# A change to a kernel

A Trainium2 kernel in raw Bass. Each change is traced through the code before it is run; then its result is given, and at the end why.

## The inputs

From the reference program:

~~~python
kernel_name = 'mk_conv_seq_d2_conv_nchw512_r2_a267be'
~~~

The reference program's inputs, by name, type and shape:

~~~text
x: float32 [8, 256, 32, 32]
L0_conv_gamma: float32 [256]
L0_conv_beta: float32 [256]
L0_conv_w_qkv: float32 [768, 256]
L0_conv_b_qkv: float32 [768]
L0_conv_w_proj: float32 [256, 256]
L0_conv_b_proj: float32 [256]
L1_conv_gn_w: float32 [256]
L1_conv_gn_b: float32 [256]
L1_conv_qkv_w: float32 [768, 256]
L1_conv_proj_w: float32 [256, 256]
L1_conv_proj_b: float32 [256]
~~~

## The kernel

This version passes the check below.

~~~python
from contextlib import ExitStack
import numpy as np
import concourse.bass as bass
from concourse import mybir
F32 = mybir.dt.float32
F32R = mybir.dt.float32r
ALU = mybir.AluOpType
ACT = mybir.ActivationFunctionType
AX = mybir.AxisListType
LAYERS, B, C, S = 2, 8, 256, 1024
HEADS, GROUPS = 8, 32
EPS = 1e-5
HD = C // HEADS
SCALE = float(HD) ** -0.5
P = 128
CT = C // P
HG = HEADS // CT
NT = S // P
HALF = 512
NH = S // HALF
BLOCKS = LAYERS * B
SLOTS = BLOCKS * CT
UNITS = NH * NT * HG
KROWS = 3 * HD
MROW = KROWS
POOLED = 7
POOLED_END = (6, 6, 4)
QUARTERS = 2 * NH
STAGE_DMAS = 2 * 3
ROW_DMAS = 16 * (NT // NH)
RING = 3
TILES = 6
MAX_GROUP = HG * NH
LEAD = 8
AHEAD = NT * HG + LEAD
LATER = 1
PV_AT = 3
PV_TILES = 2
DENSE_AT = (6, 9)
SUMS_AT = 19
SUMS_AT_END = 11
ROWS_AT = 7
START_PARTS = (0, 2, 1, 3)
V_AT, QK_AT = (1, 3, 5, 7), (1, 3)
V_OUT_AFTER, LOW_AFTER = (3, 5), (7, 11, 15, 19)
BUSY = 3, 12
STATS_AT = (37, 39, 42, 44)
GN_AT = 6
NORMALISE_AT = (13, 17, 25, 29)
LOOP_FROM, LOOP_SLOTS = 1, 4
LOOPS = (SLOTS - 4) // LOOP_SLOTS
HALVES = NH * SLOTS
END = HALVES - len(POOLED_END)
def pooled_in(half):
    return POOLED if half < END else POOLED_END[half - END]
def added(half, k):
    return sum(pooled_in(h) - 1 for h in range(half)) + k
def summed_at(half):
    hf = half % NH
    return half // NH + hf, (SUMS_AT if half < END else SUMS_AT_END) + (1 - hf) * UNITS // NH
class Slot:
    def __init__(self, n, j, phase):
        self.n, self.j = n, j
        self.g = phase % 2
        self.qk = phase % 2
        self.v = (phase // 2) % 2
        self.phase = phase
def plain(n):
    return Slot(n, n // 2, n % 4)
def looped(i, k):
    return Slot(LOOP_SLOTS * i + LOOP_FROM + k, 2 * i + (LOOP_FROM + k) // 2, (LOOP_FROM + k) % 4)
def write_slots(slot):
    for n in range(SLOTS):
        slot(plain(n), first=n == 0, has_next=n + 1 < SLOTS, has_second=n + 2 < SLOTS, has_third=n + 3 < SLOTS)
def max_unit_at(n, u):
    w = AHEAD + u
    return (n, w) if w < UNITS else (n + 1, w - UNITS)
def row_at(slot_n, u):
    e = (AHEAD + u) // MAX_GROUP
    return NT * slot_n + e
def max_ring():
    order = [("max", w) for w in range(AHEAD)]
    for n in range(SLOTS):
        for u in range(UNITS):
            w = UNITS * n + AHEAD + u
            if w < UNITS * SLOTS:
                order.append(("max", w))
            order += [("sums", half) for half in range(max(0, NH * n - 1), NH * n + NH) if summed_at(half) == (n, u)]
    order.append(("sums", HALVES - 1))
    return order
MAX_RING = max_ring()
MAX_PLACE = {use: place for place, use in enumerate(MAX_RING)}
def maxima_to(w):
    return w + 1 - AHEAD
def rows_to(row):
    return row + 1 - AHEAD // MAX_GROUP
def dense_at(u, later=0):
    v = u - later - DENSE_AT[0]
    step, part = divmod(v, 2 * HG)
    if part not in (0, DENSE_AT[1] - DENSE_AT[0]):
        return None, None
    return step, int(part > 0)
def attention_layers(nc, x, w_qkv, w_proj, pars, bias_v, bias_proj, group_in, out):
    nc.disable_value_cache = True
    ctx = ExitStack()
    with ctx:
        def sb(name, shape, dt=F32):
            return ctx.enter_context(nc.sbuf_tensor(name, shape, dt))
        def bank(name):
            return ctx.enter_context(nc.psum_tensor(name, [P, HALF], F32))
        def sem(name):
            return ctx.enter_context(nc.semaphore(name))
        between = nc.dram_tensor("between", [B, CT, P, S], F32).ap()
        wq = sb("wq", [P, CT, 3 * C])
        wp = sb("wp", [P, CT, C])
        bv = sb("bv", [P, HALF])
        par = sb("par", [P, 2, 8])
        bp = sb("bp", [P, CT])
        group = sb("group", [P, P])
        ones = sb("ones", [P, HD])
        eps = sb("eps", [P, CT])
        neg_half = sb("neg_half", [P, CT])
        xn = [sb(f"xn{b}", [P, CT, S]) for b in range(2)]
        stats = sb("stats", [P, CT, NH, 6])
        mv = sb("mv", [P, CT, QUARTERS, 2])
        sq4 = sb("sq4", [P, CT, QUARTERS])
        channel_mv = sb("channel_mv", [P, CT, 2])
        inv_count = sb("inv_count", [P, CT, QUARTERS])
        sq = sb("sq", [P, CT])
        gm = sb("gm", [P, CT, 2])
        var = sb("var", [P, CT])
        rstd = sb("rstd", [P, CT])
        gn_a = sb("gn_a", [P, CT])
        gn_c = sb("gn_c", [P, CT])
        stage = {w: sb("stage_" + w, [P, S], F32R) for w in ("qh", "ql", "kh", "kl")}
        qs = [sb(f"qs{b}", [P, HG, S], F32R) for b in range(2)]
        ks = [sb(f"ks{b}", [P, HG, S], F32R) for b in range(2)]
        v = [sb(f"v{b}", [P, NT, C]) for b in range(2)]
        pt = [sb(f"pt{b}", [P, HG, HALF]) for b in range(TILES)]
        acc = [sb(f"acc{b}", [P, HG, HALF]) for b in range(NH)]
        raw_max = sb("raw_max", [P, 2, NT // NH, NH])
        neg_max = sb("neg_max", [P, HG, NT // NH], F32R)
        raw = sb("raw", [P, HALF])
        turned = sb("turned", [P, HALF])
        rden = sb("rden", [P, HALF // HD])
        att = sb("att", [P, CT, S])
        res = sb("res", [P, CT * NH, HALF])
        ps_s = ctx.enter_context(nc.psum_tensor("ps_s", [P, 2 * RING * HALF], F32))
        def score_bank(b):
            return ps_s[:, b * HALF:(b + 1) * HALF]
        ps_m = [score_bank(b) for b in range(RING)]
        ps_t = [score_bank(b) for b in (4, 5, 3)]
        ps_v = bank("ps_v")
        ps_d = bank("ps_d")
        loaded = sem("constants_loaded")
        weights = sem("weights_loaded")
        wproj_loaded = sem("wproj_loaded")
        x_loaded = sem("x_loaded")
        res_loaded = sem("res_loaded")
        stored = sem("stored")
        staged = [sem(f"staged_head{h}") for h in range(HG)]
        constants_set = sem("constants_set")
        ones_row_set = sem("ones_row_set")
        bn_done = sem("bn_done")
        mv_done = sem("mv_done")
        mv_summed = sem("mv_summed")
        gm_ready = sem("gm_ready")
        gm_done = sem("gm_done")
        gn_step = sem("gn_step")
        xn_done = sem("xn_done")
        qk_ready = sem("qk_ready")
        qkh_done = sem("qkh_done")
        qkl_done = sem("qkl_done")
        v_ready = sem("v_ready")
        v_done = sem("v_done")
        proj_ready = sem("proj_ready")
        proj_done = sem("proj_done")
        sm_ready = sem("sm_ready")
        max_done = sem("max_done")
        wide_done = sem("wide_done")
        neg_done = sem("neg_done")
        row_loaded = [sem(f"row_loaded_head{h}") for h in range(HG)]
        st_ready = sem("st_ready")
        exp_done = sem("exp_done")
        pv_done = sem("pv_done")
        pool_added = sem("pool_added")
        last_tile_added = sem("last_tile_added")
        sum_ready = sem("sum_ready")
        raw_done = sem("raw_done")
        divide_step = sem("divide_step")
        norm_done = sem("norm_done")
        start_banks = [ps_d] + ps_m
        last_bank = ps_m[(MAX_PLACE["sums", HALVES - 1] + 1) % RING]
        def tile_of(half, t):
            return pt[(NT * half + t) % TILES]
        block = ctx.enter_context(nc.Block())
        @block.sync
        def _(sp):
            def load_block(layer, src, image, parity):
                for ct in range(CT):
                    sp.dma_start(xn[parity][:, ct, :], src[image, ct]).then_inc(x_loaded, 16)
                sp.dma_start(par[:, parity, :], pars[layer]).then_inc(x_loaded, 16)
            def load_weights(layer):
                sp.dma_start(wq[:, :, :], w_qkv[layer]).then_inc(weights, 16)
                sp.dma_start(bv[:, :], bias_v[layer]).then_inc(weights, 16)
            def load_residual(layer, src, image):
                for ct in range(CT):
                    sp.dma_start(res[:, NH * ct:NH * ct + NH, :],
                                 src[image, ct].rearrange("p (h s) -> p h s", h=NH)).then_inc(res_loaded, 16)
                sp.dma_start(bp[:, :], bias_proj[layer]).then_inc(res_loaded, 16)
            def store_piece(dst, j, image, piece):
                sp.wait_ge(proj_done, CT * NH * j + piece + 1)
                h, ct = piece // CT, piece % CT
                sp.dma_start(dst[image, ct][:, h * HALF:(h + 1) * HALF],
                             res[:, NH * ct + h, :]).then_inc(stored, 16)
            def stage_head(n, b, h):
                if h == 0:
                    sp.wait_ge(qkl_done, 4 * n + 4)
                for dst, parts in ((ks[b], ("kh", "kl", "kh")), (qs[b], ("qh", "qh", "ql"))):
                    for r, part in enumerate(parts):
                        sp.dma_start(dst[HD * r:HD * (r + 1), h, :].bitcast(F32),
                                     stage[part][HD * h:HD * (h + 1), :].bitcast(F32)).then_inc(staged[h], 16)
            def load_row(row, b, e):
                hf, h = e // HG, e % HG
                if row < AHEAD // MAX_GROUP:
                    sp.wait_ge(wide_done, NT // NH * (row + 1))
                else:
                    sp.wait_ge(neg_done, rows_to(row))
                for t in range(NT // NH):
                    c = hf * HALF + t * P
                    sp.dma_start(qs[b][MROW:MROW + 1, h, c:c + P].bitcast(F32), neg_max[:, h, t:t + 1].bitcast(F32),
                                 allow_slow_non_contiguous=True).then_inc(row_loaded[h], 16)
            def slot_row(s, u, has_next=True):
                e = row_at(0, u)
                if e < NT:
                    load_row(row_at(s.n, u), s.qk, e)
                elif has_next:
                    load_row(row_at(s.n, u), 1 - s.qk, e - NT)
            load_block(0, x, 0, 0)
            sp.dma_start(group[:, :], group_in).then_inc(loaded, 16)
            load_weights(0)
            sp.wait_ge(x_loaded, 48)
            load_block(0, x, 1, 1)
            sp.dma_start(wp[:, :, :], w_proj[0]).then_inc(wproj_loaded, 16)
            def stage_queries(h):
                for r, part in enumerate(("qh", "qh", "ql")):
                    sp.dma_start(qs[0][HD * r:HD * (r + 1), h, :].bitcast(F32),
                                 stage[part][HD * h:HD * (h + 1), :].bitcast(F32)).then_inc(staged[h], 16)
            def stage_keys(h, rows):
                for r in rows:
                    part = ("kh", "kl", "kh")[r]
                    sp.dma_start(ks[0][HD * r:HD * (r + 1), h, :].bitcast(F32),
                                 stage[part][HD * h:HD * (h + 1), :].bitcast(F32)).then_inc(staged[h], 16)
            sp.wait_ge(qkl_done, NH)
            stage_queries(0)
            sp.wait_ge(qkl_done, 2 * NH)
            stage_keys(0, (0, 1))
            stage_queries(1)
            stage_queries(2)
            stage_queries(3)
            stage_keys(3, (0, 1, 2))
            for e in range(AHEAD // MAX_GROUP):
                load_row(e, 0, e)
            def slot(s, next_layer=None, dsrc=None, ddst=None, done_layer=None, has_next=True):
                if has_next and not (isinstance(s.n, int) and s.n == 0):
                    sp.wait_ge(st_ready, UNITS * s.n)
                for u in range(0, UNITS, MAX_GROUP):
                    if has_next and u < HG * MAX_GROUP:
                        stage_head(s.n + 1, 1 - s.qk, u // MAX_GROUP)
                    slot_row(s, u + ROWS_AT, has_next)
                    piece = u // MAX_GROUP
                    if s.g == 1 and piece == LOAD_AT and next_layer is not None:
                        sp.wait_ge(qkl_done, 4 * (2 * s.j + 2))
                        load_block(next_layer, x if next_layer == 0 else between, s.j + 2 - B * next_layer, s.v)
                    if s.g == 1 and piece == RESIDUAL_AT:
                        if not (isinstance(s.j, int) and s.j == 0):
                            sp.wait_ge(stored, 16 * CT * NH * s.j)
                        load_residual(done_layer, dsrc, s.j - B * done_layer)
                    if s.g == 0 and ddst is not None and piece < CT * NH:
                        store_piece(ddst, s.j - 1, s.j - 1 - B * done_layer, piece)
            def body(i, next_layer, done_layer):
                dsrc, ddst = (x, between) if done_layer == 0 else (between, out)
                for k in range(LOOP_SLOTS):
                    s = looped(i, k)
                    if isinstance(i, int) and s.n == 2 * B - 2:
                        sp.wait_ge(qk_ready, 4 * 2 * B)
                        sp.wait_ge(v_done, 4 * B)
                        load_weights(1)
                    slot(s, next_layer, dsrc, ddst, done_layer)
                    if isinstance(i, int) and s.g == 0 and s.j == B:
                        sp.dma_start(wp[:, :, :], w_proj[1]).then_inc(wproj_loaded, 16)
            slot(plain(0))
            turn = B // 2 - 1
            body(0, 0, 0)
            for i in range(1, turn):
                body(i, 0, 0)
            body(turn, 1, 0)
            for i in range(turn + 1, LOOPS):
                body(i, 1, 1)
            for n in range(LOOP_FROM + LOOPS * LOOP_SLOTS, SLOTS):
                slot(plain(n), None, between, out, 1, n + 1 < SLOTS)
            for piece in range(CT * NH):
                store_piece(out, BLOCKS - 1, B - 1, piece)
            sp.wait_ge(stored, 16 * CT * NH * BLOCKS)
        @block.tensor
        def _(pe):
            def scores_t(s, u, has_third):
                hf, t, h = u // (NT * HG), u // HG % NT, u % HG
                if UNITS * s.n + u >= RING:
                    pe.wait_ge(exp_done, UNITS * s.n + u - RING + 1)
                else:
                    pe.wait_ge(wide_done, AHEAD // 2 - (0 if u == 2 else 2))
                if t == 0:
                    pe.wait_ge(row_loaded[h], ROW_DMAS * (NH * s.n + hf + 1))
                pe.matmul(ps_t[(UNITS * s.n + u) % RING][:, :], ks[s.qk][0:KROWS + 1, h, t * P:(t + 1) * P],
                          qs[s.qk][0:KROWS + 1, h, hf * HALF:(hf + 1) * HALF],
                          start=True, stop=True).then_inc(st_ready, 1)
            def max_bank_free(place):
                if place >= RING:
                    kind, number = MAX_RING[place - RING]
                    if kind == "max" and number < AHEAD:
                        pe.wait_ge(wide_done, number // 2 + 1)
                    elif kind == "max":
                        pe.wait_ge(max_done, maxima_to(number))
                    else:
                        pe.wait_ge(norm_done, number + 1)
            def scores_for_max(slot_n, slot_qk, u):
                n, w = max_unit_at(slot_n, u)
                b = slot_qk if w >= AHEAD else 1 - slot_qk
                hf, h, t, kf = w // (NT * HG), w // MAX_GROUP % HG, w // NH % (NT // NH), w % NH
                if w % MAX_GROUP == 0 and hf == 0:
                    pe.wait_ge(staged[h], 16 * STAGE_DMAS * (n + 1))
                place = MAX_PLACE["max", UNITS * n + w]
                max_bank_free(place)
                c = hf * HALF + t * P
                pe.matmul(ps_m[place % RING][:, :], qs[b][0:KROWS, h, c:c + P],
                          ks[b][0:KROWS, h, kf * HALF:(kf + 1) * HALF],
                          start=True, stop=True).then_inc(sm_ready, 1)
            def weighted_values(s, hf, t):
                half = NH * s.n + hf
                pe.wait_ge(exp_done, HG * (NT * half + t + 1))
                if t == 0:
                    if isinstance(half, int) and half == 0:
                        pe.wait_ge(qkl_done, 4 + 3)
                    else:
                        pe.wait_ge(raw_done, half)
                    if hf == 0:
                        pe.wait_ge(v_done, 4 * s.j + 4)
                        if s.g == 0 and 0 < s.n < SLOTS - 2:
                            pe.wait_ge(gm_done, s.j + 2)
                for h in range(HG):
                    c = (s.g * HG + h) * HD
                    mm = pe.matmul(ps_v[HD * h:HD * (h + 1), :], v[s.v][:, t, c:c + HD],
                                   tile_of(half, t)[:, h, :], start=(t == 0), stop=(t == NT - 1))
                mm.then_inc(pv_done, 1)
            def sums(half, tiles, first=True, last=True):
                place = MAX_PLACE["sums", half]
                if first:
                    max_bank_free(place)
                for k, t in enumerate(tiles):
                    if t == ALL_BUT_LAST:
                        pe.wait_ge(last_tile_added, 16 * (half + 1))
                    elif t == POOLED_TILES:
                        pe.wait_ge(pool_added, added(half, pooled_in(half) - 1))
                    else:
                        pe.wait_ge(exp_done, HG * (NT * half + t + 1))
                    tile = acc[half % NH] if t < 0 else tile_of(half, t)
                    for h in range(HG):
                        mm = pe.matmul(ps_m[place % RING][HD * h:HD * (h + 1), :], ones[:, :], tile[:, h, :],
                                       start=first and k == 0, stop=last and k == len(tiles) - 1)
                if last:
                    mm.then_inc(sum_ready, 1)
            def project_qk(g, parity, r, kt, bank=ps_d):
                which, hf = r // NH, r % NH
                c = which * C + g * P
                mm = pe.matmul(bank[:, :], wq[:, kt, c:c + P], xn[parity][:, kt, hf * HALF:(hf + 1) * HALF],
                               start=(kt == 0), stop=(kt == CT - 1))
                if kt == CT - 1:
                    mm.then_inc(qk_ready, 1)
            def project_v(parity, r, t, bank=ps_d):
                for kt in range(CT):
                    mm = pe.matmul(bank[:, t * C:(t + 1) * C], xn[parity][:, kt, (2 * r + t) * P:(2 * r + t + 1) * P],
                                   wq[:, kt, 2 * C:3 * C], start=(kt == 0), stop=(kt == CT - 1))
                if t == 1:
                    mm.then_inc(v_ready, 1)
            def project_out(piece, kt, bank=ps_d):
                hf, ct = piece // CT, piece % CT
                mm = pe.matmul(bank[:, :], wp[:, kt, ct * P:(ct + 1) * P],
                               att[:, kt, hf * HALF:(hf + 1) * HALF], start=(kt == 0), stop=(kt == CT - 1))
                if kt == CT - 1:
                    mm.then_inc(proj_ready, 1)
            def group_stats(j, bank):
                pe.wait_ge(mv_summed, j + 1)
                mm = pe.matmul(bank[:, 0:2 * CT], group[:, :], channel_mv[:, :, :], start=True, stop=True)
                mm.then_inc(gm_ready, 1)
            def dense(s, u, first, has_next, has_second):
                step, part = dense_at(u)
                if step is None:
                    return
                if step < 0:
                    if has_next and not first:
                        project_qk(1 - s.g, s.v if s.g == 0 else 1 - s.v, 3, part)
                    return
                r = step % 4
                if step < 4:
                    if s.g == 0 and not first:
                        if part == 0:
                            if r == 0:
                                pe.wait_ge(qkl_done, 4 * (s.n + 1) + 4)
                            else:
                                pe.wait_ge(proj_done, 4 * (s.j - 1) + r)
                            pe.wait_ge(norm_done, NH * s.n - 1 + r // CT)
                            if r == 0 and s.j == B + 1:
                                pe.wait_ge(wproj_loaded, 32)
                        project_out(r, part)
                    if s.g == 1 and has_second:
                        if part == 0:
                            if r == 0:
                                pe.wait_ge(qkl_done, 4 * (s.n + 1) + 4)
                            else:
                                pe.wait_ge(v_done, 4 * (s.j + 1) + r)
                        project_v(1 - s.v, r, part)
                elif has_second:
                    if part == 0:
                        if r:
                            pe.wait_ge(qkl_done, 4 * (s.n + 2) + r)
                        elif s.g == 1:
                            pe.wait_ge(v_done, 4 * (s.j + 1) + 4)
                        else:
                            pe.wait_ge(xn_done, CT * NH * (s.j + 2))
                            if s.n == 2 * B - 2:
                                pe.wait_ge(weights, 64)
                            if not first:
                                pe.wait_ge(proj_done, 4 * s.j)
                    project_qk(s.g, 1 - s.v, r, part)
                elif not has_next and LAST_OUT <= step < LAST_OUT + CT:
                    piece = step - LAST_OUT
                    if part == 0:
                        pe.wait_ge(proj_done, 4 * s.j + piece)
                        pe.wait_ge(norm_done, NH * s.n + 1)
                    project_out(piece, part)
            def slot(s, first=False, has_next=True, has_second=True, has_third=True):
                prev = None if first else Slot(s.n - 1, s.j - (1 - s.g), (s.phase + 3) % 4)
                for u in range(UNITS):
                    scores_t(s, u, has_third)
                    dense(s, u, first, has_next, has_second)
                    if s.g == 0 and has_second and not first and u == GN_AT:
                        pe.wait_ge(raw_done, NH * s.n)
                        group_stats(s.j + 1, ps_v)
                    if has_next or AHEAD + u < UNITS:
                        scores_for_max(s.n, s.qk, u)
                    for half in range(max(0, NH * s.n - 1), NH * s.n + 1):
                        if summed_at(half) == (s.n, u):
                            if half < END:
                                sums(half, (ALL_BUT_LAST,))
                            else:
                                sums(half, (*range(pooled_in(half), NT), POOLED_TILES))
                    if not has_next and u == LAST_SUMS_AT:
                        sums(HALVES - 1, (*range(POOLED_END[-1], NT - 2), POOLED_TILES), last=False)
                    if u % (PV_TILES * HG) == PV_AT:
                        for done in range(u // HG - PV_TILES, u // HG):
                            if done >= 0:
                                weighted_values(s, done // NT, done % NT)
                            elif not first:
                                weighted_values(prev, NH - 1, NT + done)
                    if not has_next and u == LAST_KT0_AT:
                        pe.wait_ge(proj_done, 4 * (BLOCKS - 1) + CT)
                        pe.wait_ge(norm_done, HALVES - 2)
                        project_out(CT, 0)
                    if not has_next and u == LAST_KT0_AT + 1:
                        max_bank_free(MAX_PLACE["sums", HALVES - 1] + 1)
                        project_out(CT + 1, 0, last_bank)
            def keep_busy(count):
                for _ in range(count):
                    pe.matmul(ps_t[0][:, 0:P], group[:, :], group[:, :], start=True, stop=True)
            START_BANKS = (ps_v, ps_d)
            def scores_for_wide_max(w, last=True):
                h, t, kf = w // MAX_GROUP, w // NH % (NT // NH), w % NH
                if w % MAX_GROUP == 0:
                    pe.wait_ge(staged[h % HG], 16 * STAGE_DMAS)
                if w % 2 == 0 and w >= 2 * RING:
                    pe.wait_ge(wide_done, w // 2 - RING + 1)
                hf, h = h // HG, h % HG
                c = hf * HALF + t * P
                mm = pe.matmul(score_bank(w % (2 * RING)), qs[0][0:KROWS, h, c:c + P],
                               ks[0][0:KROWS, h, kf * HALF:(kf + 1) * HALF], start=True, stop=True)
                if last:
                    mm.then_inc(sm_ready, 1)
            pe.wait_ge(loaded, 16)
            keep_busy(BUSY[0])
            group_stats(0, ps_v)
            keep_busy(BUSY[1])
            pe.wait_ge(weights, 32)
            pe.wait_ge(wproj_loaded, 16)
            for r in range(4):
                if r < NH:
                    pe.wait_ge(xn_done, CT * (r + 1))
                for kt in range(CT):
                    project_qk(0, 0, r, kt, start_banks[r])
                if r == 1:
                    pe.wait_ge(gm_done, 1)
                    group_stats(1, ps_v)
            for r, bank in enumerate(START_BANKS):
                if r == 0:
                    pe.wait_ge(gm_done, 2)
                else:
                    pe.wait_ge(qkl_done, 1)
                for t in range(2):
                    project_v(0, r, t, bank)
            for w in range(AHEAD):
                group_of, place = divmod(w, MAX_GROUP)
                if w >= MAX_GROUP and place not in QK_AT:
                    scores_for_wide_max(w, last=False)
                scores_for_wide_max(w)
                if group_of == 0 and place in V_AT:
                    r, t = 2 + V_AT.index(place) // 2, V_AT.index(place) % 2
                    if t == 0:
                        pe.wait_ge(v_done, r - 1)
                    project_v(0, r, t, START_BANKS[r % 2])
                if group_of >= 1 and place in QK_AT:
                    r, kt = group_of - 1, QK_AT.index(place)
                    if kt == 0:
                        if r < 2:
                            pe.wait_ge(v_done, 3 + r)
                        else:
                            pe.wait_ge(qkl_done, 4 + r - 1)
                    project_qk(1, 0, r, kt, START_BANKS[r % 2])
            pe.wait_ge(ones_row_set, 2)
            write_slots(slot)
            last = plain(SLOTS - 1)
            for t in range(NT - PV_TILES, NT):
                sums(HALVES - 1, (t,), first=False, last=t == NT - 1)
                weighted_values(last, NH - 1, t)
            pe.wait_ge(norm_done, HALVES)
            project_out(CT, 1)
            project_out(CT + 1, 1, last_bank)
        @block.scalar
        def _(act):
            def exp(s, u):
                half_of, t, h = u // (NT * HG), u // HG % NT, u % HG
                half = NH * s.n + half_of
                before = NT * half + t - TILES
                if h == 0 and before >= 0:
                    act.wait_ge(pv_done, before + 1)
                    old, k = divmod(before, NT)
                    if k < pooled_in(old):
                        act.wait_ge(pool_added, added(old, max(1, k)))
                    elif old < END:
                        act.wait_ge(last_tile_added, 16 * (old + 1))
                    else:
                        act.wait_ge(sum_ready, old + 1)
                act.wait_ge(st_ready, UNITS * s.n + u + 1)
                act.activation(tile_of(half, t)[:, h, :], ps_t[(UNITS * s.n + u) % RING][:, :], ACT.Exp, scale=SCALE).then_inc(exp_done, 1)
            def values_out(half):
                act.wait_ge(pv_done, NT * half + NT)
                if not (isinstance(half, int) and half == 0):
                    act.wait_ge(norm_done, half)
                act.activation(raw[:, :], ps_v[:, :], ACT.Identity).then_inc(raw_done, 1)
            def qk_high(n, g, parity, r, bank=ps_d):
                which, hf = r // NH, r % NH
                if r == 0 and not (isinstance(n, int) and n == 0):
                    for h in range(HG):
                        act.wait_ge(staged[h], 16 * STAGE_DMAS * n)
                act.wait_ge(qk_ready, 4 * n + r + 1)
                dst = stage["qh" if which == 0 else "kh"]
                act.activation(dst[:, hf * HALF:(hf + 1) * HALF], bank[:, :], ACT.Identity,
                               bias=par[:, parity, 4 + 2 * which + g:5 + 2 * which + g]).then_inc(qkh_done, 1)
            def group_stats_out(j, bank):
                act.wait_ge(gm_ready, j + 1)
                act.activation(gm[:, :, :], bank[:, 0:2 * CT].rearrange("p (c k) -> p c k", c=CT),
                               ACT.Identity).then_inc(gm_done, 1)
            def normalise(j, parity, part):
                ct, cols = part // NH, slice(part % NH * HALF, (part % NH + 1) * HALF)
                act.wait_ge(gn_step, GN_STEPS * (j + 1))
                act.activation(xn[parity][:, ct, cols], xn[parity][:, ct, cols], ACT.Identity,
                               scale=gn_a[:, ct:ct + 1], bias=gn_c[:, ct:ct + 1]).then_inc(xn_done, 1)
            def slot(s, first=False, has_next=True, has_second=True, has_third=True):
                for u in range(UNITS):
                    exp(s, u)
                    if u == PV_AT + LATER and not first:
                        values_out(NH * s.n - 1)
                    if u == PV_AT + LATER + UNITS // NH:
                        values_out(NH * s.n)
                    if s.g == 0 and has_second and not first and u == GN_AT + LATER:
                        group_stats_out(s.j + 1, ps_v)
                    if s.g == 0 and has_second and not first and u in NORMALISE_AT:
                        normalise(s.j + 1, 1 - s.v, NORMALISE_AT.index(u))
                    step, part = dense_at(u, LATER)
                    if part == 1 and step < 0 and has_next and not first:
                        qk_high(s.n + 1, 1 - s.g, s.v if s.g == 0 else 1 - s.v, 3)
                    if part == 1 and step >= 4 and has_second:
                        qk_high(s.n + 2, s.g, 1 - s.v, step - 4)
            group_stats_out(0, ps_v)
            for part in START_PARTS:
                normalise(0, 0, part)
            for r in range(4):
                qk_high(0, 0, 0, r, start_banks[r])
                if r == 1:
                    group_stats_out(1, ps_v)
            act.wait_ge(qkl_done, 2 * NH)
            for h, rows in ((0, (2,)), (1, (0, 1, 2)), (2, (0, 1, 2))):
                for r in rows:
                    part = ("kh", "kl", "kh")[r]
                    act.dma_start(ks[0][HD * r:HD * (r + 1), h, :].bitcast(F32),
                                  stage[part][HD * h:HD * (h + 1), :].bitcast(F32)).then_inc(staged[h], 16)
            for r in range(4):
                qk_high(1, 1, 0, r, ps_v if r % 2 == 0 else ps_d)
                normalise(1, 1, r)
            write_slots(slot)
            values_out(NH * SLOTS - 1)
        @block.vector
        def _(dve):
            def max_unit(slot_n, u):
                n, w = max_unit_at(slot_n, u)
                e, t, kf = w // MAX_GROUP, w // NH % (NT // NH), w % NH
                dve.wait_ge(sm_ready, UNITS * n + w + 1)
                if w % MAX_GROUP == 0 and rows_to(NT * n + e - 2) > 0:
                    dve.wait_ge(neg_done, rows_to(NT * n + e - 2))
                dve.tensor_reduce(raw_max[:, e % 2, t, kf:kf + 1], ps_m[MAX_PLACE["max", UNITS * n + w] % RING][:, :],
                                  AX.X, ALU.max)\
                   .then_inc(max_done, 1)
                if w % MAX_GROUP == MAX_GROUP - 1:
                    dve.wait_ge(max_done, maxima_to(UNITS * n + w))
                    if not (isinstance(n, int) and NT * n + e < HG):
                        dve.wait_ge(row_loaded[e % HG], ROW_DMAS * (NH * n + e // HG))
                    dve.tensor_reduce(neg_max[:, e % HG, :], raw_max[:, e % 2, :, :], AX.X, ALU.max,
                                      negate=True).then_inc(neg_done, 1)
            def wide_max(p):
                e, t = divmod(p, NT // NH)
                dve.wait_ge(sm_ready, 2 * p + 2)
                if t == 0 and e >= HG:
                    dve.wait_ge(row_loaded[e % HG], ROW_DMAS)
                b = 2 * p % (2 * RING)
                dve.tensor_reduce(neg_max[:, e % HG, t:t + 1], ps_s[:, b * HALF:(b + 2) * HALF], AX.X, ALU.max,
                                  negate=True).then_inc(wide_done, 1)
            def qk_low(n, g, parity, r, bank=ps_d):
                which, hf = r // NH, r % NH
                cols = slice(hf * HALF, (hf + 1) * HALF)
                hi, lo = (stage["qh"], stage["ql"]) if which == 0 else (stage["kh"], stage["kl"])
                dve.wait_ge(qkh_done, 4 * n + r + 1)
                dve.scalar_tensor_tensor(out=lo[:, cols], in0=bank[:, :],
                                         scalar=par[:, parity, 4 + 2 * which + g:5 + 2 * which + g],
                                         in1=hi[:, cols].bitcast(F32), op0=ALU.add,
                                         op1=ALU.subtract).then_inc(qkl_done, 1)
            def v_out(j, parity, r, bank=ps_d):
                dve.wait_ge(v_ready, 4 * j + r + 1)
                if r == 0 and j == B:
                    dve.wait_ge(weights, 64)
                dve.tensor_tensor(v[parity][:, 2 * r:2 * r + 2, :], bank[:, :].rearrange("p (t c) -> p t c", t=2),
                                  bv[:, :].rearrange("p (t c) -> p t c", t=2), ALU.add).then_inc(v_done, 1)
            def channel_stats(j, parity, part):
                ct, hf = part // NH, part % NH
                if part == 0:
                    dve.wait_ge(x_loaded, 48 * (j + 1))
                dve.bn_stats(stats[:, ct, hf, :], xn[parity][:, ct, hf * HALF:(hf + 1) * HALF]).then_inc(bn_done, 1)
            def add_quarters(j):
                dve.wait_ge(mv_done, MV_STEPS * (j + 1))
                dve.tensor_reduce(channel_mv[:, :, :], mv[:, :, :, :].rearrange("p c q k -> p c k q"),
                                  AX.X, ALU.add).then_inc(mv_summed, 1)
            def divide(half, g, hf):
                bank = MAX_PLACE["sums", half] % RING
                dve.wait_ge(sum_ready, half + 1)
                dve.transpose(turned[:, :], ps_m[bank][:, :]).then_inc(divide_step, 1)
                dve.wait_ge(divide_step, 3 * half + 1)
                dve.reciprocal(rden[:, :], turned[:, 0:HALF:HD]).then_inc(divide_step, 1)
                dve.wait_ge(divide_step, 3 * half + 2)
                dve.transpose(ps_m[bank][:, :], rden[:, :].unsqueeze(2).to_broadcast([P, HALF // HD, HD]))\
                   .then_inc(divide_step, 1)
                dve.wait_ge(raw_done, half + 1)
                dve.wait_ge(divide_step, 3 * half + 3)
                dve.tensor_tensor(att[:, g, hf * HALF:(hf + 1) * HALF], raw[:, :], ps_m[bank][:, :],
                                  ALU.mult).then_inc(norm_done, 1)
            def project_out(j, piece, bank=ps_d):
                hf, ct = piece // CT, piece % CT
                if piece == 0:
                    dve.wait_ge(res_loaded, 48 * (j + 1))
                dve.wait_ge(proj_ready, 4 * j + piece + 1)
                r = res[:, NH * ct + hf, :]
                dve.scalar_tensor_tensor(out=r, in0=bank[:, :], scalar=bp[:, ct:ct + 1], in1=r,
                                         op0=ALU.add, op1=ALU.add).then_inc(proj_done, 1)
            def slot(s, first=False, has_next=True, has_second=True, has_third=True):
                for u in range(UNITS):
                    step, part = dense_at(u, LATER)
                    if part == 1 and 0 <= step < 4:
                        if s.g == 0 and not first:
                            project_out(s.j - 1, step)
                        if s.g == 1 and has_second:
                            v_out(s.j + 1, 1 - s.v, step)
                    if part == 1 and not has_next and LAST_OUT <= step < LAST_OUT + CT:
                        project_out(s.j, step - LAST_OUT)
                    step, part = dense_at(u, 2 * LATER)
                    if part == 1 and step < 0 and has_next and not first:
                        qk_low(s.n + 1, 1 - s.g, s.v if s.g == 0 else 1 - s.v, 3)
                    if part == 1 and step >= 4 and has_second:
                        qk_low(s.n + 2, s.g, 1 - s.v, step - 4)
                    if has_next or AHEAD + u < UNITS:
                        max_unit(s.n, u)
                    for half in range(max(0, NH * s.n - 1), NH * s.n + 1):
                        if summed_at(half) == (s.n, u):
                            if half % NH == 0 and s.g == 0 and not first:
                                dve.wait_ge(proj_ready, 4 * s.j)
                            divide(half, half // NH % CT, half % NH)
                    if s.g == 1 and has_third and u in STATS_AT:
                        channel_stats(s.j + 2, s.v, STATS_AT.index(u))
                    if s.g == 1 and has_third and u == QUARTERS_AT:
                        add_quarters(s.j + 2)
            for part in range(CT * NH):
                channel_stats(0, 0, part)
            add_quarters(0)
            for part in range(CT * NH):
                channel_stats(1, 1, part)
            add_quarters(1)
            for r in range(4):
                qk_low(0, 0, 0, r, start_banks[r])
            dve.wait_ge(weights, 32)
            v_out(0, 0, 0, ps_v)
            v_out(0, 0, 1, ps_d)
            for p in range(AHEAD // 2):
                wide_max(p)
                for r, after in enumerate(V_OUT_AFTER):
                    if p == after:
                        v_out(0, 0, r + 2, ps_v if r % 2 == 0 else ps_d)
                for r, after in enumerate(LOW_AFTER):
                    if p == after:
                        qk_low(1, 1, 0, r, ps_v if r % 2 == 0 else ps_d)
            write_slots(slot)
            divide(HALVES - 1, 1, NH - 1)
            project_out(BLOCKS - 1, CT)
            project_out(BLOCKS - 1, CT + 1, last_bank)
        @block.gpsimd
        def _(pool):
            def mean_square(j):
                pool.wait_ge(bn_done, CT * NH * (j + 1))
                parts = stats[:, :, :, :].rearrange("p c h (o k) -> p c (h o) k", o=2)
                mean, m2 = parts[:, :, :, 1], parts[:, :, :, 2]
                pool.tensor_tensor(sq4[:, :, :], mean, mean, ALU.mult).then_inc(mv_done, 1)
                pool.tensor_tensor(mv[:, :, :, 1], m2, inv_count[:, :, :], ALU.mult).then_inc(mv_done, 1)
                pool.tensor_copy(mv[:, :, :, 0], mean).then_inc(mv_done, 1)
                pool.wait_ge(mv_done, MV_STEPS * j + 3)
                pool.tensor_tensor(mv[:, :, :, 1], mv[:, :, :, 1], sq4[:, :, :], ALU.add).then_inc(mv_done, 1)
            def scale_and_shift(j, parity):
                pool.wait_ge(gm_done, j + 1)
                step = [0]
                def then(ins):
                    ins.then_inc(gn_step, 1)
                    step[0] += 1
                    pool.wait_ge(gn_step, GN_STEPS * j + step[0])
                then(pool.tensor_tensor(sq[:, :], gm[:, :, 0], gm[:, :, 0], ALU.mult))
                then(pool.tensor_tensor(var[:, :], gm[:, :, 1], sq[:, :], ALU.subtract))
                then(pool.tensor_tensor(var[:, :], var[:, :], eps[:, :], ALU.add))
                then(pool.tensor_tensor(rstd[:, :], var[:, :], neg_half[:, :], ALU.pow))
                then(pool.tensor_tensor(gn_a[:, :], rstd[:, :], par[:, parity, 0:2], ALU.mult))
                then(pool.tensor_tensor(sq[:, :], gm[:, :, 0], gn_a[:, :], ALU.mult))
                then(pool.tensor_tensor(gn_c[:, :], par[:, parity, 2:4], sq[:, :], ALU.subtract))
            def add(half, hf, t):
                pool.wait_ge(exp_done, HG * (NT * half + t + 1))
                if t == 1:
                    if not (isinstance(half, int) and half < NH):
                        pool.wait_ge(sum_ready, half - 1)
                    a = tile_of(half, 0)
                else:
                    pool.wait_ge(pool_added, added(half, t - 1))
                    a = acc[hf]
                pool.tensor_tensor(acc[hf][:, :, :], a[:, :, :], tile_of(half, t)[:, :, :], ALU.add).then_inc(pool_added, 1)
            def add_last_tile(half, hf):
                pool.wait_ge(exp_done, HG * (NT * half + NT))
                pool.wait_ge(pool_added, added(half, POOLED - 1))
                pool.dma_start(acc[hf][:, :, :], tile_of(half, POOLED)[:, :, :], accum_op=ALU.add).then_inc(last_tile_added, 16)
            def slot(s, first=False, has_next=True, has_second=True, has_third=True):
                if s.g == 0 and has_second and not first:
                    scale_and_shift(s.j + 1, 1 - s.v)
                for hf in range(NH):
                    for t in range(1, pooled_in(NH * s.n + hf)):
                        add(NH * s.n + hf, hf, t)
                        if s.g == 1 and has_third and hf == 1 and t == 3:
                            mean_square(s.j + 2)
                    if NH * s.n + hf < END:
                        add_last_tile(NH * s.n + hf, hf)
            for tile, value in ((ones, 1.0), (neg_half, -0.5), (eps, EPS)):
                pool.memset(tile[:, :], value).then_inc(constants_set, 1)
            pool.memset(inv_count[:, :, :], QUARTERS / S).then_inc(constants_set, 1)
            pool.wait_ge(constants_set, 4)
            mean_square(0)
            scale_and_shift(0, 0)
            mean_square(1)
            scale_and_shift(1, 1)
            for b in range(2):
                pool.memset(ks[b][MROW:MROW + 1, :, :].bitcast(F32), 1.0).then_inc(ones_row_set, 1)
                pool.wait_ge(ones_row_set, b + 1)
            write_slots(slot)
MV_STEPS = 4
GN_STEPS = 7
LAST_OUT = 5
LOAD_AT, RESIDUAL_AT = 2, 4
QUARTERS_AT = 60
LAST_SUMS_AT = 59
LAST_KT0_AT = 60
POOLED_TILES, ALL_BUT_LAST = -1, -2
_OUT = (B, C, 32, 32)
def kernel(x, L0_conv_gamma, L0_conv_beta, L0_conv_w_qkv, L0_conv_b_qkv, L0_conv_w_proj, L0_conv_b_proj,
           L1_conv_gn_w, L1_conv_gn_b, L1_conv_qkv_w, L1_conv_proj_w, L1_conv_proj_b):
    import concourse.bacc as bacc
    from concourse.bass_utils import run_bass_kernel_spmd
    def tiles(a):
        return np.ascontiguousarray(a.reshape(CT, P, -1).transpose(1, 0, 2))
    def qkv(w):
        return tiles(w.reshape(HEADS, 3, HD, C).transpose(3, 1, 0, 2).reshape(C, 3 * C))
    def columns(a):
        return a.reshape(CT, P).T
    no_bias = np.zeros(3 * C, np.float32)
    biases = [np.asarray(b).reshape(HEADS, 3, HD).transpose(1, 0, 2).reshape(3, C)
              for b in (L0_conv_b_qkv, no_bias)]
    norms = [(L0_conv_gamma, L0_conv_beta), (L1_conv_gn_w, L1_conv_gn_b)]
    arrays = {
        "x_dram": np.ascontiguousarray(np.asarray(x).reshape(B, CT, P, S)),
        "w_qkv_dram": np.stack([qkv(np.asarray(w)) for w in (L0_conv_w_qkv, L1_conv_qkv_w)]),
        "w_proj_dram": np.stack([tiles(np.asarray(w).T) for w in (L0_conv_w_proj, L1_conv_proj_w)]),
        "pars_dram": np.stack([np.concatenate([columns(np.asarray(a)) for a in (g, b, bias[0], bias[1])], axis=1)
                               for (g, b), bias in zip(norms, biases)]),
        "bias_v_dram": np.stack([np.ascontiguousarray(np.broadcast_to(np.tile(bias[2], HALF // C), (P, HALF)))
                                 for bias in biases]),
        "bias_proj_dram": np.stack([np.ascontiguousarray(columns(np.asarray(b)))
                                    for b in (L0_conv_b_proj, L1_conv_proj_b)]),
        "group_dram": np.kron(np.eye(P * GROUPS // C), np.full((C // GROUPS,) * 2, GROUPS / C / QUARTERS)).astype(np.float32),
    }
    nc = bacc.Bacc("TRN2", target_bir_lowering=False, num_devices=1)
    args = [nc.dram_tensor(name, a.shape, F32, kind="ExternalInput").ap() for name, a in arrays.items()]
    out = nc.dram_tensor("out_dram", [B, CT, P, S], F32, kind="ExternalOutput").ap()
    attention_layers(nc, *args, out)
    r = run_bass_kernel_spmd(nc, [arrays], core_ids=[0])
    return r.results[0]["out_dram"].reshape(_OUT)
~~~

## The check

Each version is built for the chip and then run in the instruction-level simulator with its race detector on. The run must end, and the outputs must be finite and agree with the reference within bounds. A version can fail by a data race, a semaphore race, a deadlock, NaN or inf, wrong values, a read of memory that it has not written, or a refusal by the build. The simulator fills memory that was never written with NaN and refuses most reads of bytes that still belong to an earlier tile.

## Change 1, to the kernel above

~~~diff
--- before.py
+++ after.py
@@ -34,11 +34,12 @@
 LEAD = 8
 AHEAD = NT * HG + LEAD
 LATER = 1
-PV_AT = 3
-PV_TILES = 2
-DENSE_AT = (6, 9)
-SUMS_AT = 19
-SUMS_AT_END = 11
+PV_BLOCKS = {2: (-3, -2, -1), 12: (0, 1), 22: (2, 3, 4)}
+LAST_TILES = 3
+VALUES_OUT_AT = 3
+DENSE_AT = ((6, 9), (16, 20), (25, 26), (30, 31))
+SUMS_AT = 22
+SUMS_AT_END = 22
 ROWS_AT = 7
 START_PARTS = (0, 2, 1, 3)
 V_AT, QK_AT = (1, 3, 5, 7), (1, 3)
@@ -46,7 +47,7 @@
 BUSY = 3, 12
 STATS_AT = (37, 39, 42, 44)
 GN_AT = 6
-NORMALISE_AT = (13, 17, 25, 29)
+NORMALISE_AT = (14, 18, 25, 29)
 LOOP_FROM, LOOP_SLOTS = 1, 4
 LOOPS = (SLOTS - 4) // LOOP_SLOTS
 HALVES = NH * SLOTS
@@ -95,11 +96,11 @@
 def rows_to(row):
     return row + 1 - AHEAD // MAX_GROUP
 def dense_at(u, later=0):
-    v = u - later - DENSE_AT[0]
-    step, part = divmod(v, 2 * HG)
-    if part not in (0, DENSE_AT[1] - DENSE_AT[0]):
-        return None, None
-    return step, int(part > 0)
+    half, v = divmod(u - later, UNITS // NH)
+    for k, places in enumerate(DENSE_AT):
+        if v in places:
+            return len(DENSE_AT) * half + k, places.index(v)
+    return None, None
 def attention_layers(nc, x, w_qkv, w_proj, pars, bias_v, bias_proj, group_in, out):
     nc.disable_value_cache = True
     ctx = ExitStack()
@@ -457,12 +458,12 @@
                                 sums(half, (*range(pooled_in(half), NT), POOLED_TILES))
                     if not has_next and u == LAST_SUMS_AT:
                         sums(HALVES - 1, (*range(POOLED_END[-1], NT - 2), POOLED_TILES), last=False)
-                    if u % (PV_TILES * HG) == PV_AT:
-                        for done in range(u // HG - PV_TILES, u // HG):
-                            if done >= 0:
-                                weighted_values(s, done // NT, done % NT)
-                            elif not first:
-                                weighted_values(prev, NH - 1, NT + done)
+                    for tile in PV_BLOCKS.get(u % (UNITS // NH), ()):
+                        done = u // (UNITS // NH) * NT + tile
+                        if done >= 0:
+                            weighted_values(s, done // NT, done % NT)
+                        elif not first:
+                            weighted_values(prev, NH - 1, NT + done)
                     if not has_next and u == LAST_KT0_AT:
                         pe.wait_ge(proj_done, 4 * (BLOCKS - 1) + CT)
                         pe.wait_ge(norm_done, HALVES - 2)
@@ -528,7 +529,7 @@
             pe.wait_ge(ones_row_set, 2)
             write_slots(slot)
             last = plain(SLOTS - 1)
-            for t in range(NT - PV_TILES, NT):
+            for t in range(NT - LAST_TILES, NT):
                 sums(HALVES - 1, (t,), first=False, last=t == NT - 1)
                 weighted_values(last, NH - 1, t)
             pe.wait_ge(norm_done, HALVES)
@@ -577,9 +578,9 @@
             def slot(s, first=False, has_next=True, has_second=True, has_third=True):
                 for u in range(UNITS):
                     exp(s, u)
-                    if u == PV_AT + LATER and not first:
+                    if u == VALUES_OUT_AT and not first:
                         values_out(NH * s.n - 1)
-                    if u == PV_AT + LATER + UNITS // NH:
+                    if u == VALUES_OUT_AT + UNITS // NH:
                         values_out(NH * s.n)
                     if s.g == 0 and has_second and not first and u == GN_AT + LATER:
                         group_stats_out(s.j + 1, ps_v)
@@ -790,11 +791,11 @@
             write_slots(slot)
 MV_STEPS = 4
 GN_STEPS = 7
-LAST_OUT = 5
+LAST_OUT = 6
 LOAD_AT, RESIDUAL_AT = 2, 4
 QUARTERS_AT = 60
-LAST_SUMS_AT = 59
-LAST_KT0_AT = 60
+LAST_SUMS_AT = 62
+LAST_KT0_AT = 62
 POOLED_TILES, ALL_BUT_LAST = -1, -2
 _OUT = (B, C, 32, 32)
 def kernel(x, L0_conv_gamma, L0_conv_beta, L0_conv_w_qkv, L0_conv_b_qkv, L0_conv_w_proj, L0_conv_b_proj,
~~~

### Trace

1. Hunks in the diff's order.
 - Constants: `PV_BLOCKS` puts weighted-value tiles at local units 2, 12 and 22 (`ps_v`, `pt`, `pv_done`). `VALUES_OUT_AT` is 3, down from 4. `DENSE_AT` becomes four pairs (`ps_d`). `SUMS_AT` goes 19→22 and `SUMS_AT_END` 11→22 (`ps_m` ring, `sum_ready`).
 - `NORMALISE_AT`: 13, 17 become 14, 18 (`xn`).
 - `dense_at`: steps are counted by half of a slot.
 - Tensor loop: PV blocks come from the dictionary.
 - Tail: three last tiles.
 - Scalar loop: `values_out` position.
 - `LAST_OUT` 5→6, `LAST_SUMS_AT` 59→62, `LAST_KT0_AT` 60→62.

 Constants used below: UNITS = 64, 32 units per half, NT = 8, HG = 4, SLOTS = 32, HALVES = 64, END = 61, AHEAD = 40, RING = 3, TILES = 6.

2. PV blocks. Local 12 handles tiles 0 and 1 (exp units 0..7), 22 handles tiles 2, 3, 4 (units up to 19), and local 2 of the next half handles 5, 6, 7. All eight tiles run once, in order. Does `pt` reuse stall? Exp of tile t waits `pv_done` for the tile six earlier. At local 12 (t=3) that is previous tile 5, issued at local 2. At local 24 (t=6) it is tile 0, issued at local 12. Every producer lies earlier in the PE order than the unit that needs it, so this wait closes.

3. `values_out` at unit 3. ACT runs exp(3), which needs the scores of PE unit 3; the PV block at PE unit 2 is already issued by then. `pv_done` reaches NT*half + NT, and `raw_done` is raised before PE's `group_stats` at unit 6, ahead of which PE executes `pe.wait_ge(raw_done, NH * s.n)`. Tile 0 of the new half, at local 12, waits `raw_done` and, for g=0 slots, `gm_done` at `s.j + 2`. `ps_v` is therefore ordered among PV, `values_out` and group statistics.

4. Dense schedule. Steps 0..3 sit at units (6,9), (16,20), (25,26), (30,31), and steps 4..7 at 32 more. Is the spill of step 7 lost? It was split across slots before; now PE runs both parts at 62 and 63. With `later=1`, u=0 gives divmod(-1, 32) = (-1, 31), so step -1, part 1: ACT runs `qk_high(s.n + 1, ..., 3)`. DVE with `later=2` does the matching `qk_low` at u=1. PE with `later=0` never sees a negative step, so nothing runs twice.
 For a middle slot, `proj_done`, `v_done` and `qkl_done` come from DVE at 10, 21, 27, 32, 43, 54, 60 and next-slot 1. PE needs them at 16, 25, 30, 38, 48, 57, 62 and next-slot 6. This closes for slots with `has_second`.

5. Sums of ordinary halves. Half 2n is summed at (n, 54), half 2n+1 at (n+1, 22). `MAX_RING` is rebuilt from the same `summed_at`, and PE emits the max before the sums, as the ring lists them. The divide at that unit needs `raw_done` from local 3. The projection of pieces 2 and 3 starts at unit 25, after the divide at 22. Pool's `sum_ready, half - 1` is met one half earlier. For halves below END the tile guard is Pool's work or `last_tile_added`, not `sum_ready`, so later sums do not hold exp back.

6. Sums of the last halves. Half 61 is not below END, so `summed_at(61)` = (30 + 1, `SUMS_AT_END`) = (31, 22); before, it was (31, 11). `pooled_in(61)` = 6, so PE itself reads tiles 6 and 7: `sums(half, (*range(pooled_in(half), NT), POOLED_TILES))`.
 Who overwrites tile 6 of half 61? In slot 31, half 62, exp at u=16 has t=4, h=0, and `before = NT * half + t - TILES` = 496 + 4 - 6 = 494 = 8*61 + 6. So old = 61 and k = 6. `if k < pooled_in(old)` is 6 < 6, false. `elif old < END` is 61 < 61, false. The branch taken is `act.wait_ge(sum_ready, old + 1)`, that is 62.

7. Can `sum_ready` reach 62 before that exp? Only `mm.then_inc(sum_ready, 1)` raises it, once per half. Halves 0..60 give 61 (half 60 at (30, 54)). The 62nd is half 61's, on PE after `scores_t(s, 22)`.
 PE's road to unit 22 passes `scores_t` at u=19, which executes `pe.wait_ge(exp_done, UNITS * s.n + u - RING + 1)` = 1984 + 17 = 2001. Exps up to unit 15 of slot 31 give 2000. The missing one is exp 16, which waits for the sums at unit 22. PE is stuck at 19 and ACT at 16: a cycle on every schedule. With the old place 11 the sums preceded unit 19 and the wait was met.

8. Could the waits break the cycle by another route? The Trainium skill's PSUM page has MATMULs starting and completing in program order, while ScalarE is a strict FIFO; a later `sums` cannot overtake unit 19's wait. The Bass code issues each stream as written, so nothing reorders it.

9. The tail, as if the cycle were absent. `LAST_OUT` = 6 puts piece 0 at 57, 58 and piece 1 at 62, 63. At u=62 PE also runs `pe.wait_ge(proj_done, 4 * (BLOCKS - 1) + CT)` = 62, while only piece 0 has a DVE result, so the count is 61. Piece 1's second matmul comes at unit 63, behind that wait.
 DVE would take piece 1 with `later=1` at u=64, and the loop ends at 63, so `project_out(s.j, 1)` is never issued at all. This is a second, independent hang, met later than the one in step 7.

10. Other places. `NORMALISE_AT` moves ACT work by one unit; `normalise` waits `gn_step`, and PE waits `xn_done` at 38. `LAST_TILES` = 3 matches the three tiles of a local-2 block. For sums, however, `range(POOLED_END[-1], NT - 2)` plus the tail's 5, 6, 7 takes tile 5 of half 63 twice, which would give a wrong denominator if the run got there. No unordered access was found in earlier slots: PV, raw, sums and dense are each guarded by the waits quoted.

11. Weighing. First in time is the cycle in slot 31: exp 16 waits for `sum_ready` 62, and the sums that raise it stand behind PE's wait for exp 16. It holds on every schedule. The missing DVE piece and the doubled tile lie behind it. The forecast is a hang.

Verdict before the run: it deadlocks (chance of passing: 2 in 100).

### Result

The version deadlocked.

~~~text
DeadlockException: Deadlock detected!
simulate(): machine quiescent with 28 timeline(s) still parked — deadlock:
  core 0 I-14906: parked on SemWait { wait: SyncWait { sync_type: semaphore, id: 135, ant_name: Some("exp_done"), wait_mode: sem_ge_imm, wait_value: Some(2001), wait_reg: None }, receive_overhead_ns: 29 }
  core 0 I-20884: parked on SemWait { wait: SyncWait { sync_type: semaphore, id: 139, ant_name: Some("sum_ready"), wait_mode: sem_ge_imm, wait_value: Some(62), wait_reg: None }, receive_overhead_ns: 4 }
  core 0 I-2403: parked on SemWait { wait: SyncWait { sync_type: semaphore, id: 129, ant_name: Some("neg_done"), wait_mode: sem_ge_imm, wait_value: Some(251), wait_reg: None }, receive_overhead_ns: 0 }
  core 0 I-27254: parked on SemWait { wait: SyncWait { sync_type: semaphore, id: 126, ant_name: Some("sm_ready"), wait_mode: sem_ge_imm, wait_value: Some(2044), wait_reg: None }, receive_overhead_ns: 7 }
[cut]
~~~

## Trying a fix

Steps 6 and 7 found this fault: `exp_done` 2001 is PE's wait at unit 19, `sum_ready` 62 is ACT's at exp 16, both in slot 31. Only `SUMS_AT_END` need move earlier. Steps 9 and 10 give two hidden faults, mended too: `LAST_OUT` and the doubled tile 5.

~~~diff
--- before.py
+++ after.py
@@ -40,5 +40,5 @@
 DENSE_AT = ((6, 9), (16, 20), (25, 26), (30, 31))
 SUMS_AT = 22
-SUMS_AT_END = 22
+SUMS_AT_END = 11
 ROWS_AT = 7
 START_PARTS = (0, 2, 1, 3)
@@ -458,5 +458,5 @@
                                 sums(half, (*range(pooled_in(half), NT), POOLED_TILES))
                     if not has_next and u == LAST_SUMS_AT:
-                        sums(HALVES - 1, (*range(POOLED_END[-1], NT - 2), POOLED_TILES), last=False)
+                        sums(HALVES - 1, (*range(POOLED_END[-1], NT - LAST_TILES), POOLED_TILES), last=False)
                     for tile in PV_BLOCKS.get(u % (UNITS // NH), ()):
                         done = u // (UNITS // NH) * NT + tile
@@ -792,5 +792,5 @@
 MV_STEPS = 4
 GN_STEPS = 7
-LAST_OUT = 6
+LAST_OUT = 5
 LOAD_AT, RESIDUAL_AT = 2, 4
 QUARTERS_AT = 60
~~~

Half 61 is summed at unit 11 and half 62 at 43, before PE needs exps 16 and 48 at units 19 and 51. The last block's pieces then run at 48, 52 and 57, 58; DVE finishes the second at 59, so PE's `proj_done` wait for 62 at unit 62 is met. Half 63 sums tile 4 early and 5, 6, 7 in the tail, each once. The risk left is an unseen race in the new schedule. Chance of passing: 90 in 100.

The patched version passed the check.

The pass confirms that the slot 31 cycle is gone and that nothing it hid fails the check; the patched version was not run on a chip. The patch cures the fault and adds no wait. It gives up the later sums of halves 61 and 62 and takes `LAST_OUT` back to 5; the rest of the change stays. No run tested the `LAST_OUT` or `LAST_TILES` hunk alone. The printed lines show no other place to mend.

## Why change 1 failed

The deciding rule is in the code: a wait on an in-order stream must not stand before the instruction that feeds it through another stream's wait. Before the change, `SUMS_AT_END = 11` put the sums of half 61 ahead of PE's wait for the exp that needs them. A chip would hang too: the waits are in the program, and the Trainium skill's PSUM page has matmuls in program order and ScalarE strict FIFO.

The trace in hindsight. Steps 6 and 7 decided it; both of their wait values were derived there before the run. The trace missed a like cycle that the same constant makes for half 62: exp 48 waits for `sum_ready` 63, and the sums that raise it, at unit 54, stand behind PE's wait for exp 48 at unit 51. That cycle, the hang in step 9 and the doubled tile in step 10 were never run, since the first cycle stops the failing version before them and the patched version lacks all three. With `LAST_OUT = 5` DVE finishes the second piece at unit 59, ahead of PE's wait at 62, and half 62, summed at 43, is ready for the first piece at 48.

To carry over. When the place of a sum that frees a ring tile is moved, find the first overwrite that waits for it and the first score matmul that waits for that overwrite: the sum must be issued before that matmul. Work the last halves separately where their guard differs.
